# A change to a kernel

A Trainium2 kernel in raw Bass. Each change is traced through the code before it is run; then its result is given, and at the end why.

## The inputs

The reference program's inputs, by name, type and shape:

~~~text
x: float32 [4, 512, 256]
ctx_1024: float32 [4, 512, 256]
fside_BxSxS2_0: float32 [4, 512, 512]
mask_BxSxS2_ik1: int32 [4, 512, 512]
L0_attn_a_param: float32 [256]
L0_attn_w_in: float32 [8, 32, 32]
L0_attn_w_a: float32 [8, 32, 32]
L0_xattn_in_proj_w: float32 [768, 256]
L0_xattn_in_proj_b: float32 [768]
L0_xattn_out_w: float32 [256, 256]
L0_xattn_out_b: float32 [256]
L0_ffn_W_fc: float32 [1024, 256]
L0_ffn_b_fc: float32 [1024]
L0_ffn_A_fc: float32 [16, 256]
L0_ffn_B_fc: float32 [1024, 16]
L0_ffn_W_proj: float32 [256, 1024]
L0_ffn_b_proj: float32 [256]
L0_ffn_A_proj: float32 [16, 1024]
L0_ffn_B_proj: float32 [256, 16]
L1_attn_in_proj_weight: float32 [768, 256]
L1_attn_in_proj_bias: float32 [768]
L1_attn_out_proj_weight: float32 [256, 256]
L1_attn_out_proj_bias: float32 [256]
L1_xattn_wq_k: float32 [256, 256]
L1_xattn_wq_b: float32 [256]
L1_xattn_wk_k: float32 [256, 256]
L1_xattn_wk_b: float32 [256]
L1_xattn_wv_k: float32 [256, 256]
L1_xattn_wv_b: float32 [256]
L1_xattn_wo_k: float32 [256, 256]
L1_xattn_wo_b: float32 [256]
L1_ffn_g1: float32 [256]
L1_ffn_Wq: float32 [256, 256]
L1_ffn_Wdkv: float32 [256, 128]
L1_ffn_Wuk: float32 [128, 256]
L1_ffn_Wuv: float32 [128, 256]
L1_ffn_Wo: float32 [256, 256]
L1_ffn_g2: float32 [256]
L1_ffn_gate_w: float32 [256, 8]
L1_ffn_w1: float32 [8, 256, 512]
L1_ffn_w2: float32 [8, 512, 256]
~~~

## The kernel

This version passes the check below. Parts that the changes do not touch are left out, as marked.

~~~python
import concourse.bass as bass
from concourse import mybir
from contextlib import ExitStack
F32 = mybir.dt.float32
BF16 = mybir.dt.bfloat16
I32 = mybir.dt.int32
ALU = mybir.AluOpType
ACT = mybir.ActivationFunctionType
AX = mybir.AxisListType
P = 128
NB, S, D = 4, 512, 256
H, HD = 16, 16
NT = S // P
NC = D // P
G, J = 4, 4
# ... lines 16 to 19 left out
NE, EH = 8, 512
NH = EH // P
BANK = 512
QSCALE = 0.25
LN_EPS, RMS_EPS = 1e-5, 1e-6
# ... lines 25 to 58 left out
WINDOW, ALIBI, MASKED, CAUSAL = range(4)
STEPS = {WINDOW: 1, ALIBI: NT, MASKED: NT, CAUSAL: NT}
KINDS = (WINDOW, ALIBI, MASKED, CAUSAL)
# ... lines 62 to 66 left out
def steps_of(kind):
    n, out = STEPS[kind], []
    ahead = [("S", g, s, pair) for g in range(G) for s in range(n) for pair in range(2)]
    waiting = []
    def scores(count):
        for _ in range(min(count, len(ahead))):
            out.append(ahead.pop(0))
            _, g, s, pair = out[-1]
            tick()
            if (s, pair) == (n - 1, 1):
                out.append(("P", g, 0, 0))
                waiting.append([M_AFTER[kind], ("M", g, 0, 0)])
    def tick():
        for entry in waiting:
            entry[0] -= 1
        take(lambda count, entry: count <= 0)
    def take(due):
        for late in [w for w in waiting if due(*w)]:
            waiting.remove(late)
            out.append(late[1])
    def way_out(g):
        out.append(("C", g, 0, 0))
        waiting.append([R_AFTER[kind], ("R", g, 0, 0)])
        waiting.append([N_AFTER[kind], ("N", g, 0, 0)])
    scores(2 * n + LEAD[kind])
    for g in range(G):
        for s in range(n):
            for pair in range(2):
                take(lambda count, entry: entry[:2] == ("M", g))
                out.append(("T", g, s, pair))
                tick()
                scores(1)
            if s > 0:
                out.append(("V", g, s - 1, 0))
            elif g > 0:
                take(lambda count, entry: entry[1] < g - 1)
                out.append(("V", g - 1, n - 1, 0))
                way_out(g - 1)
            if kind == MASKED:
                out.append(("E", g, s, 0))
    take(lambda count, entry: True)
    out.append(("V", G - 1, n - 1, 0))
    way_out(G - 1)
    take(lambda count, entry: True)
    return out
LEAD = {WINDOW: 2, ALIBI: 4, MASKED: 4, CAUSAL: 4}
R_AFTER = {WINDOW: 2, ALIBI: 4, MASKED: 3, CAUSAL: 4}
N_AFTER = {WINDOW: 4, ALIBI: 8, MASKED: 6, CAUSAL: 8}
M_AFTER = {WINDOW: 1, ALIBI: 2, MASKED: 2, CAUSAL: 2}
EXPERT_WORK = [("up", 0, 0)]
for _e in range(NE):
    EXPERT_WORK += [("up", _e, m) for m in range(1, NH)]
    EXPERT_WORK += [("up", _e + 1, 0)] if _e + 1 < NE else []
    EXPERT_WORK += [("down", _e, m) for m in range(NT // 2)]
ITEMS = len(EXPERT_WORK)
ITEM_AT = {w: k for k, w in enumerate(EXPERT_WORK)}
EH_SLOTS = NH + 1
EXPERT_BANKS = (6, 7)
TAIL_BANKS = (6, 7, 0, 1)
def fill_plan():
    plan, at = {}, 0
    def put(place, n):
        nonlocal at
# ... lines 130 to 138 stand in the diff
        put(("project", a), FILL["project"])
        steps = steps_of(kind)
        for k, (what, g, s, pair) in enumerate(steps):
            put(("attend", a, k), 1 if (what, s, pair) in FILL["after"][kind] or (what, g) == ("N", G - 1) else 0)
        put(("norm", a), FILL["norm"])
        if a == 0:
            put("ffn_norm", FILL["norm"])
        if a == 2:
# ... lines 147 to 157 stand in the diff
        self.per_turn, self.once, self.name = per_turn, once, name
    def at(self, turn, count):
        return turn * self.per_turn + (self.once + count)
# ... lines 161 to 181 stand in the diff
        def sb(name, shape, dt=F32):
            return ctx.enter_context(nc.sbuf_tensor(name, shape, dt))
        def events(name, per_turn, once=0):
            return Events(ctx, nc, name, per_turn, once)
        pack = sb("pack", [P, PACK_COLS])
        const = sb("const", [P, CONST_COLS], BF16)
        x = sb("x", [P, NT, D])
        y = sb("y", [P, NT, D])
        xt = sb("xt", [P, NC, S])
# ... lines 191 to 197 left out
        big = sb("big", [P, 4 * J * S])
# ... lines 199 to 202 left out
        ht = sb("ht", [P, NC, S])
        eh = sb("eh", [P, EH_SLOTS, S])
        ys = sb("ys", [P, NT, D])
# ... lines 206 to 211 left out
        ve = sb("ve", [P, NT])
        rstd = sb("rstd", [P, NT])
# ... lines 214 to 217 left out
        half = sb("half", [P, NT])
        small = sb("small", [P, 24])
        logit = sb("logit", [P, 4, NT * NE])
        spare = sb("spare", [P, 88])
        comb = sb("comb", [P, NT, NE])
        gat = sb("gat", [P, 3, NT])
        ps = ctx.enter_context(nc.psum_tensor("ps", [P, 8 * BANK], F32))
        def bank(b, n=1):
            return ps[:, b * BANK:(b + n) * BANK]
# ... lines 227 to 231 left out
        def w(name):
            at, n = PACK_AT[name]
            return pack[:, at:at + n]
        def w3(name, a):
            return w(name).rearrange("p (a n) -> p a n", a=a)
# ... lines 237 to 254 left out
        rank = big[:, 7168:7168 + 2 * NT * NE * NE].rearrange("p (a n) -> p a n", a=2)
# ... lines 256 to 265 left out
        identf = w("ident")
# ... lines 267 to 275 left out
        s_loraused = events("lora_used", 0, 4)
        s_sp = events("softplus_exp", 0, 2)
        s_prep = events("weights_prepared", 0, 1)
        s_x = events("inputs_loaded", 16 * 2)
# ... lines 280 to 285 stand in the diff
        s_sq = events("decay_squared", 1)
        s_mult = events("step_ready", 1)
        s_rg = events("recurrence_done", 1)
        s_z = events("output_tile_ready", 6 * NT)
        s_var = events("variance_ready", 7)
        s_rstd = events("rstd_ready", 7)
        s_norm = events("normalised_tile", 7 * NT)
# ... lines 293 to 297 left out
        s_xtp = events("transposed", 6)
        s_xt = events("feature_major_ready", 6)
# ... lines 300 to 306 left out
        s_sum = events("latent_attention_added", 1)
# ... lines 308 to 330 left out
        s_router = events("router_ready", 1)
        s_dif = events("router_shifted", 1)
        s_rexp = events("router_exp", 1)
# ... lines 334 to 336 left out
        s_ss = events("squares_summed", 2)
        s_out = events("stored", 16)
# ... lines 339 to 342 left out
        def _(sp):
# ... lines 344 to 348 left out
            sp.dma_start(half[:, :], ins["half"]).then_inc(s_c.sem, 16)
# ... lines 350 to 357 left out
            def expert_items(turn, first, end):
                for k in range(first, end):
                    what, e, m = EXPERT_WORK[k]
                    if what == "up" and m == NH - 1 and e + 2 < NE:
                        sp.wait_ge(s_item.sem, s_item.prior(turn, k + 1))
                        weights_up(e + 2)
                    if what == "down" and m == NT // 2 - 1 and e + 2 < NE:
                        sp.wait_ge(s_item.sem, s_item.prior(turn, k + 1))
                        weights_down(e + 2)
            def store(turn, place):
                sp.wait_ge(s_final.sem, s_final.prior(turn, NT))
                sp.dma_start(place, ys[:, :, :]).then_inc(s_out.sem, 16)
            def sequence(turn, filled):
                def one(name):
                    return ins[name][bass.ds(turn, 1)].rearrange("a p n m -> (a p) n m")
                def fill(place):
                    if filled:
                        expert_items(turn, *PLAN[place])
                        if place == FINAL:
                            store(turn, o_out)
# ... lines 378 to 380 left out
                if filled:
                    o_out = out[bass.ds(turn - 1, 1)].rearrange("a p n m -> (a p) n m")
                g_in, m_in, mt_in = one("group"), one("mask"), one("mask_t")
                if filled:
                    sp.wait_ge(s_o.sem, s_o.prior(turn, 4 * G))
                sp.dma_start(xt[:, :, :], x_in).then_inc(s_x.sem, 16)
                sp.dma_start(ct[:, :, :], c_in).then_inc(s_x.sem, 16)
                if filled:
                    first_experts()
                weights(0)
                sp.dma_start(clamp, ins["clamp"]).then_inc(s_alibi.sem, 16)
# ... lines 392 to 400 stand in the diff
                        sp.wait_ge(s_z.sem, s_z.at(turn, NT * 2 * a))
                        weights(a + 1)
                    if kind == ALIBI:
# ... lines 404 to 440 left out
            sp.wait_ge(s_o.sem, s_o.prior(NB, 4 * G))
# ... lines 442 to 444 left out
            sp.wait_ge(s_out.sem, s_out.at(NB - 1, 16))
        @block.tensor
        def _(pe):
            def product(dst, lhs_rhs):
                for i, (lhs, rhs) in enumerate(lhs_rhs):
                    ins_ = pe.matmul(dst, lhs, rhs, start=(i == 0), stop=(i == len(lhs_rhs) - 1))
                return ins_
# ... lines 452 to 465 left out
            def expert_items(turn, first, end, ring):
                for k in range(first, end):
                    what, e, m = EXPERT_WORK[k]
                    dst = bank(ring[k % len(ring)])
                    if k >= len(ring):
                        pe.wait_ge(s_done.sem, s_done.prior(turn, k - len(ring) + 1))
                    if what == "up":
                        if m == 0:
                            pe.wait_ge(s_w1[e % 2].sem, s_w1[e % 2].prior(turn, 16 * (e // 2 + 1)))
                        i = product(dst, [(w1[:, e % 2, n, m * P:(m + 1) * P], ht[:, n, :]) for n in range(NC)])
                    else:
                        if m == 0:
                            pe.wait_ge(s_w2[e % 2].sem, s_w2[e % 2].prior(turn, 16 * (e // 2 + 1)))
                            pe.wait_ge(s_done.sem, s_done.prior(turn, ITEM_AT["up", e, NH - 1] + 1))
                        for t in (2 * m, 2 * m + 1):
                            i = product(dst[:, (t % 2) * D:(t % 2 + 1) * D],
# ... lines 482 to 500 stand in the diff
                        i = pe.transpose(ps[:, 4 * BANK + t * D + c * P:4 * BANK + t * D + (c + 1) * P],
                                         xt[:, c, t * P:(t + 1) * P], identf)
                    i.then_inc(s_z.sem, 1)
                fill("rg")
                def to_feature_major(n, norm, src):
                    for t in range(NT):
                        pe.wait_ge(s_norm.sem, s_norm.at(turn, NT * norm + t + 1))
                        for c in range(NC):
                            i = pe.transpose(ps[:, (2 + c) * BANK + t * P:(2 + c) * BANK + (t + 1) * P],
                                             src[:, t, c * P:(c + 1) * P], identf)
                    i.then_inc(s_xtp.sem, 1)
                    pe.wait_ge(s_xt.sem, s_xt.at(turn, n + 1))
                def project(a, q_src, kv_src, nk=NC):
# ... lines 514 to 525 left out
                def attend(a, kind):
# ... lines 527 to 532 left out
                    for k, (what, g, s, pair) in enumerate(steps_of(kind)):
                        if k:
                            fill(("attend", a, k - 1))
                        if what == "S":
                            for h in range(J * g + 2 * pair, J * g + 2 * pair + 2):
                                if score >= 2:
                                    pe.wait_ge(s_max.sem, s_max.at(turn, score - 1))
                                dst = bank(score % 2)
# ... lines 541 to 567 left out
                        elif what == "T":
                            pe.wait_ge(s_md.sem, s_md.at(turn, 16 * (G * a + g + 1)))
                            for n in (2 * pair, 2 * pair + 1):
# ... lines 571 to 573 left out
                                dst = bank(4 + key % 2)
# ... lines 575 to 627 left out
                def project_out(a):
                    wo = attention_weights(a)[3]
                    for groups in (range(G - 1), (G - 1,)):
                        pe.wait_ge(s_o.sem, s_o.at(turn, G * a + groups[-1] + 1))
                        for t in range(NT):
# ... lines 633 to 635 left out
                            if g == G - 1:
                                i.then_inc(s_z.sem, 1)
# ... lines 638 to 652 left out
                for t in range(NT):
                    i = product(ps[:, 4 * BANK + t * D:4 * BANK + (t + 1) * D],
                                [(hid[:, m, t * P:(t + 1) * P], proj[:, m, :]) for m in range(NF)])
                    i.then_inc(s_z.sem, 1)
# ... lines 657 to 668 left out
                attend(2, MASKED)
                project_out(2)
                fill("rms")
                to_feature_major(4, 5, y)
                product(bank(0), [(w3("m_lat", NC)[:, n, :], xt[:, n, :]) for n in range(NC)]).then_inc(s_lat.sem, 1)
                pe.wait_ge(s_latc.sem, s_latc.at(turn, 1))
                lat = ct[:, 0:1, :]
                fill(("xt", 3))
                project(3, xt, lat, nk=1)
# ... lines 678 to 691 stand in the diff
            step = Steps(s_act)
            act.wait_ge(s_sp.sem, 1)
            act.activation(small[:, 2:4], small[:, 0:2], ACT.Exp, scale=-1.0).then_inc(s_act.sem, step.one())
            act.wait_ge(s_act.sem, step.so_far())
            act.activation(small[:, 4:6], small[:, 2:4], ACT.Copy, bias=1.0).then_inc(s_act.sem, step.one())
# ... lines 697 to 699 left out
            def expert_items(turn, first, end, ring):
                for k in range(first, end):
                    what, e, m = EXPERT_WORK[k]
                    if what == "up":
# ... lines 704 to 715 stand in the diff
                for c in range(NC):
# ... lines 717 to 736 stand in the diff
                        for c in range(NC):
                            bias = b[:, c:c + 1] if b is not None else 0.0
                            i = act.activation(parts[:, o, 0, c, :], bank(2 * o + c), ACT.Identity, bias=bias, scale=scale)
                        i.then_inc(s_p[0].sem, 1)
                        for c in range(NC):
                            bias = b[:, c:c + 1] if b is not None else 0.0
                            i = act.activation(qk[:, o, c, :], bank(2 * o + c), ACT.Identity, bias=bias, scale=scale)
                        i.then_inc(s_f.sem, 1)
                def attend(a, kind):
                    key = J * QUADS_BEFORE[kind]
                    for k, (what, g, s, pair) in enumerate(steps_of(kind)):
# ... lines 748 to 755 left out
                        elif what == "C":
                            act.wait_ge(s_pv.sem, s_pv.at(turn, quad(kind, g, STEPS[kind] - 1) + 1))
                            act.activation(ot[:, g, :], bank(3), ACT.Copy).then_inc(s_oc.sem, 1)
                        elif what == "T":
# ... lines 760 to 764 left out
                            lo = s * P if kind == CAUSAL else 0
                            for n in (2 * pair, 2 * pair + 1):
                                act.wait_ge(s_t.sem, s_t.at(turn, key + 1))
                                act.activation(prob[:, slot, n, lo:S], bank(4 + key % 2)[:, lo:S], ACT.Exp)\
                                   .then_inc(s_exp.sem, 1)
# ... lines 770 to 775 stand in the diff
                attend(0, WINDOW)
                fill(("norm", 0))
                copy_xt(1)
                for m in range(NF):
                    act.wait_ge(s_h.sem, s_h.at(turn, m + 1))
                    act.activation(hid[:, m, :], bank(m % 4), ACT.Gelu, bias=w("fc_b")[:, m:m + 1]).then_inc(s_hc.sem, 1)
                fill("ffn_norm")
                copy_xt(2)
                fill(("xt", 1))
# ... lines 785 to 792 left out
                attend(2, MASKED)
                fill(("norm", 2))
                act.wait_ge(s_norm.sem, s_norm.at(turn, 5 * NT))
                squares().then_inc(s_ss.sem, 1)
                fill("rms")
                copy_xt(4)
                act.wait_ge(s_lat.sem, s_lat.at(turn, 1))
                act.activation(ct[:, 0, :], bank(0), ACT.Copy).then_inc(s_latc.sem, 1)
                fill(("xt", 3))
                split(3, None, None)
# ... lines 803 to 817 stand in the diff
            pool.memset(va[:, :, :, :].rearrange("p t h n -> p (t h n)"), 1.0).then_inc(s_set.sem, 1)
            pool.memset(ones[:, 0:HD], 0.0).then_inc(s_set.sem, 1)
            pool.memset(ones[:, HD:32], 1.0).then_inc(s_set.sem, 1)
# ... lines 821 to 823 left out
                pool.partition_all_reduce(small[:, 20 + n:21 + n], small[:, 18 + n:19 + n], P, RMAX)\
                    .then_inc(s_amaxall.sem, 1)
            pool.wait_ge(s_c.sem, 16 * 5)
# ... lines 827 to 833 stand in the diff
                def add_bias(n, name):
                    pool.wait_ge(s_xtp.sem, s_xtp.at(turn, n + 1))
                    pool.tensor_tensor(x[:, :, :], x[:, :, :], w(name).rearrange("p (a n) -> p a n", a=1)
                                       .to_broadcast([P, NT, D]), ALU.add).then_inc(s_bias.sem, 1)
                for n, name in enumerate(("l0_ob", "proj_b", "l1_ob", "x_ob")):
                    inverse_root(n)
                    add_bias(n, name)
                pool.wait_ge(s_side.sem, s_side.at(turn, 16 * 3))
                for g in range(G):
                    for s in range(NT):
# ... lines 844 to 847 left out
                        for n in range(2, J):
                            i = pool.tensor_tensor(prob[:, 2 + q_ % 2, n, :], prob[:, q_ % 2, n, :], grp[:, s, :], ALU.mult)
                        i.then_inc(s_pgp.sem, 1)
                inverse_root(4)
# ... lines 852 to 861 stand in the diff
            step = Steps(s_vec)
            dve.wait_ge(s_w.sem, 16)
            dve.wait_ge(s_set.sem, 4)
            ap = w("a_param")
            dve.tensor_scalar(small[:, 0:2], ap, -1.0, None, ALU.mult).then_inc(s_vec.sem, step.one())
            dve.wait_ge(s_vec.sem, step.so_far())
            dve.tensor_tensor(small[:, 0:2], small[:, 0:2], ap, ALU.max).then_inc(s_sp.sem, 1)
            for name, at in (("l0_qb", 8), ("l1_qb", 10), ("x_qb", 16)):
                dve.tensor_scalar(small[:, at:at + 2], w(name), QSCALE, None, ALU.mult).then_inc(s_vec.sem, step.one())
            for n, name in enumerate(("fc", "proj")):
# ... lines 872 to 875 left out
            dve.tensor_scalar(scale, scale, 1.0 / QMAX, None, ALU.mult).then_inc(s_vec.sem, step.one())
            dve.wait_ge(s_vec.sem, step.so_far())
            dve.reciprocal(inv, scale).then_inc(s_vec.sem, step.one())
            dve.wait_ge(s_vec.sem, step.so_far())
            for n, name in enumerate(("fc", "proj")):
                wt = w(name)
                dve.tensor_scalar(qtmp, wt, inv[:, n:n + 1], ROUND, ALU.mult, ALU.add).then_inc(s_vec.sem, step.one())
                dve.wait_ge(s_vec.sem, step.so_far())
                dve.tensor_scalar(qtmp, qtmp, -ROUND, QMAX, ALU.add, ALU.min).then_inc(s_vec.sem, step.one())
                dve.wait_ge(s_vec.sem, step.so_far())
                dve.tensor_scalar(qtmp, qtmp, -QMAX - 1.0, scale[:, n:n + 1], ALU.max, ALU.mult).then_inc(s_vec.sem, step.one())
                dve.wait_ge(s_vec.sem, step.so_far())
                dve.tensor_tensor(qtmp, qtmp, wt, ALU.subtract).then_inc(s_vec.sem, step.one())
                dve.wait_ge(s_vec.sem, step.so_far())
                dve.tensor_tensor(wt, wt, qtmp, ALU.add).then_inc(s_vec.sem, step.one())
                dve.wait_ge(s_vec.sem, step.so_far())
                dve.wait_ge(s_lora.sem, n + 1)
                dve.scalar_tensor_tensor(wt, bank(4 * n, 4), LORA_SCALING, wt, ALU.mult, ALU.add).then_inc(s_vec.sem, step.one())
            dve.wait_ge(s_act.sem, ACT_ONCE)
            e_, u_, l_ = small[:, 2:4], small[:, 4:6], small[:, 6:8]
            dve.tensor_scalar(u_, u_, -1.0, 1e-30, ALU.add, ALU.add).then_inc(s_vec.sem, step.one())
            dve.tensor_scalar(l_, l_, 1e-30, None, ALU.add).then_inc(s_vec.sem, step.one())
            dve.wait_ge(s_vec.sem, step.so_far())
            dve.reciprocal(u_, u_).then_inc(s_vec.sem, step.one())
            dve.wait_ge(s_vec.sem, step.so_far())
            dve.tensor_tensor(l_, l_, u_, ALU.mult).then_inc(s_vec.sem, step.one())
            dve.wait_ge(s_vec.sem, step.so_far())
            dve.tensor_tensor(l_, l_, e_, ALU.mult).then_inc(s_vec.sem, step.one())
            dve.tensor_scalar(small[:, 12:14], ap, 0.0, None, ALU.max).then_inc(s_vec.sem, step.one())
            dve.wait_ge(s_vec.sem, step.so_far())
            dve.tensor_tensor(l_, l_, small[:, 12:14], ALU.add).then_inc(s_vec.sem, step.one())
            dve.wait_ge(s_vec.sem, step.so_far())
            dve.tensor_scalar(small[:, 12:14], l_, -4.0, None, ALU.mult).then_inc(s_prep.sem, 1)
            carried = []
            def carry():
                dve.memset(spare[:, len(carried):len(carried) + 1], 0.0)
                carried.append(0)
            def expert_item(turn, k, ring):
                what, e, m = EXPERT_WORK[k]
                src = bank(ring[k % len(ring)])
                if what == "up":
                    slot = eh[:, (NH * e + m) % EH_SLOTS, :]
                    dve.wait_ge(s_th.sem, s_th.prior(turn, NH * e + m + 1))
                    dve.scalar_tensor_tensor(slot, slot, 1.0, src, ALU.add, ALU.mult).then_inc(s_done.sem, 1)
                else:
                    dve.wait_ge(s_item.sem, s_item.prior(turn, k + 1))
                    if e:
                        dve.wait_ge(s_done.sem, s_done.prior(turn, ITEM_AT["down", e - 1, m] + 1))
# ... lines 924 to 927 left out
            def final_norm(turn):
                dve.wait_ge(s_done.sem, s_done.prior(turn, ITEMS))
                for t in range(NT):
                    dve.bn_stats(fstats[:, t, :], ys[:, t, :]).then_inc(s_fstat.sem, 1)
                dve.wait_ge(s_fstat.sem, s_fstat.prior(turn, NT))
                carry()
                for t in range(NT):
                    dve.bn_aggr(fmv[:, t, :], fstats[:, t, :]).then_inc(s_fmv.sem, 1)
                dve.wait_ge(s_fmv.sem, s_fmv.prior(turn, NT))
                dve.tensor_scalar(fve[:, :], fmv[:, :, 1], LN_EPS, None, ALU.add).then_inc(s_fvar.sem, 1)
                dve.wait_ge(s_frstd.sem, s_frstd.prior(turn, 1))
# ... lines 939 to 944 stand in the diff
                todo = list(range(ITEMS))
                def fill(place):
                    if not filled:
                        return
                    first, end = PLAN[place]
                    while todo and todo[0] < (end if place in CATCH_UP else first):
# ... lines 951 to 966 stand in the diff
                for c in range(NC):
# ... lines 968 to 975 stand in the diff
                    carry()
                    for t in range(NT):
# ... lines 978 to 988 stand in the diff
                        if zi and t == 0:
                            dve.wait_ge(s_bias.sem, s_bias.at(turn, zi))
                        if zi:
# ... lines 992 to 1001 stand in the diff
                           .then_inc(s_norm.sem, 1)
                def split(a, vb):
                    for o in range(2):
                        f = qk[:, o, :, :]
                        dve.wait_ge(s_f.sem, s_f.at(turn, 2 * a + o + 1))
                        dve.tensor_tensor(f, f, parts[:, o, 0, :, :], ALU.subtract).then_inc(s_vec.sem, step.one())
# ... lines 1008 to 1010 left out
                        dve.tensor_tensor(parts[:, o, 2, :, :], f, parts[:, o, 1, :, :], ALU.subtract)\
# ... lines 1012 to 1022 left out
                def attend(a, kind):
                    score = J * QUADS_BEFORE[kind]
                    for k, (what, g, s, pair) in enumerate(steps_of(kind)):
                        if k:
                            fill(("attend", a, k - 1))
                        if what == "S":
                            for n in (2 * pair, 2 * pair + 1):
# ... lines 1030 to 1032 left out
                                src = bank(score % 2)
# ... lines 1034 to 1043 left out
                        elif what == "P":
                            m, p3 = mx[:, g, :, :], mp[:, g, :, :, :]
                            dve.wait_ge(s_max.sem, s_max.at(turn, J * (QUADS_BEFORE[kind] + (g + 1) * STEPS[kind])))
                            dve.tensor_scalar(p3[:, :, 0, :], m, -1.0, None, ALU.mult).then_inc(s_vec.sem, step.one())
                            dve.wait_ge(s_vec.sem, step.so_far())
                            dve.scalar_tensor_tensor(mr[:, :, :], m, -1.0, p3[:, :, 0, :], ALU.mult, ALU.subtract).then_inc(s_vec.sem, step.one())
# ... lines 1050 to 1052 left out
                            dve.tensor_tensor(p3[:, :, 2, :], mr[:, :, :], p3[:, :, 1, :], ALU.subtract).then_inc(s_mp.sem, 1)
                        elif what == "E":
# ... lines 1055 to 1061 left out
                            for n in range(2):
                                i = dve.tensor_tensor(prob[:, 2 + slot, n, :], prob[:, slot, n, :], grp[:, s, :], ALU.mult)
                            i.then_inc(s_pg.sem, 1)
                        elif what == "R":
                            dve.wait_ge(s_sum_in.sem, s_sum_in.at(turn, 16 * (G * a + g + 1)))
                            dve.reciprocal(sums[:, :], sums[:, :]).then_inc(s_rc.sem, 1)
                        elif what == "N":
                            dve.wait_ge(s_rc_in.sem, s_rc_in.at(turn, 16 * (G * a + g + 1)))
                            carry()
                            dve.stream_shuffle(rinv, xt[:, 1, :], [HD] * 32).then_inc(s_vec.sem, step.one())
# ... lines 1072 to 1093 stand in the diff
                dve.wait_ge(s_vec.sem, step.so_far())
                fill(("xt", 2))
# ... lines 1096 to 1164 stand in the diff
def by_heads(np, v):
    a = v.reshape(v.shape[:-1] + (H // NC, NC, HD))
    return np.ascontiguousarray(np.moveaxis(a, (-3, -2, -1), (-1, -3, -2))).reshape(v.shape)
def lay_out(np, i):
    def rows(m):
        return np.ascontiguousarray(m.reshape(m.shape[0] // P, P, -1).transpose(1, 0, 2)).reshape(P, -1)
    def padded(m):
        out = np.zeros((G, J, 32, D), np.float32)
        out[:, :, 0:HD] = m.reshape(G, J, HD, D)
        return np.ascontiguousarray(out.reshape(G, P, D).transpose(1, 0, 2)).reshape(P, G * D)
# ... lines 1175 to 1207 left out
    half = np.zeros((P, D), np.float32)
# ... lines 1209 to 1234 left out
    one = np.ones((3, H, S), bf16)
# ... lines 1236 to 1259 left out
~~~

## The check

Each version is built for the chip and then run in the instruction-level simulator with its race detector on. The run must end, and the outputs must be finite and agree with the reference within bounds. A version can fail by a data race, a semaphore race, a deadlock, NaN or inf, wrong values, a read of memory that it has not written, or a refusal by the build. The simulator fills memory that was never written with NaN and refuses most reads of bytes that still belong to an earlier tile. The race detector takes semaphore waits and drains, with what follows from them, as order. Queue order serves between TensorE's matmuls and transposes, except in the row-tile case below; on another engine it does not order a compute instruction's write after an earlier compute instruction's read, whatever the distance. It also counts as data races, when nothing orders them, two engines on one PSUM bank and 32-partition quadrant, reads included; two matmuls from different row tiles of one tiling mode into one bank and quadrant; and two Pool instructions in which different Q7 cores both read or both write the same 16 partitions, the cores being counted from each operand's start partition. A wait on an engine's compute instruction covers its earlier compute instructions. Most reads of SBUF or PSUM bytes last written under another tensor's name are refused, padding included.

## Change 1, to the kernel above

~~~diff
--- before.py
+++ after.py
@@ -130,9 +130,7 @@
         n = min(n, ITEMS - at)
         plan[place] = (at, at + n)
         at += n
-    put("load", FILL["load"])
     put("gates", FILL["gates"])
-    put("decay", FILL["decay"])
     put("rg", FILL["norm"])
     for a, kind in enumerate(KINDS):
         put(("xt", a), FILL["xt"])
@@ -147,11 +145,11 @@
             put("rms", FILL["norm"])
     final = next(place for place, (_, end) in plan.items() if end == ITEMS)
     return plan, final
-FILL = {"load": 0, "gates": 2, "decay": 2, "norm": 1, "xt": 0, "project": 3,
+FILL = {"gates": 2, "norm": 2, "xt": 0, "project": 3,
         "after": {WINDOW: (("V", 0, 0),), ALIBI: (("V", 1, 0), ("V", 3, 0)), MASKED: (("V", 0, 0), ("V", 2, 0)), CAUSAL: (("V", 1, 0),)}}
 PLAN, FINAL = fill_plan()
 assert FINAL[0] in ("attend", "project") and FINAL[1] == 3, FINAL
-CATCH_UP = {"load", "gates", FINAL} | {(what, a) for what in ("xt", "project") for a in range(len(KINDS))}
+CATCH_UP = {FINAL} | {(what, a) for what in ("xt", "project") for a in range(len(KINDS))}
 class Events:
     def __init__(self, ctx, nc, name, per_turn, once=0):
         self.sem = ctx.enter_context(nc.semaphore(name))
@@ -161,21 +159,24 @@
     def prior(self, turn, count):
         return turn * self.per_turn + (self.once + count - self.per_turn)
 class Steps:
-    def __init__(self, counted):
-        self.counted, self.count, self.turn = counted, 0, None
+    def __init__(self, counted, late=False):
+        self.counted, self.late, self.count, self.turn = counted, late, 0, None
     def one(self):
         self.count += 1
         return 1
     def so_far(self):
-        return self.count if self.turn is None else self.counted.at(self.turn, self.count)
+        if self.turn is None:
+            return self.count
+        return (self.counted.prior if self.late else self.counted.at)(self.turn, self.count)
     def begin(self, turn):
         if self.turn is None:
             assert self.count == self.counted.once, (self.counted.name, "once", self.count)
         self.count, self.turn = 0, turn
     def end(self):
         assert self.count == self.counted.per_turn, (self.counted.name, "per turn", self.count)
-VECTOR_ONCE, VECTOR_TURN = 25, 161
+VECTOR_ONCE, VECTOR_TURN = 25, 134
 ACT_ONCE, ACT_TURN = 3, 1
+TAIL_TURN = 27
 def decoder(nc, ins, out):
     ctx = ExitStack()
     with ctx:
@@ -280,6 +281,7 @@
         s_alibi = events("alibi_loaded", 16 * 2)
         s_side = events("group_and_mask_loaded", 16 * 3)
         s_vec = events("vector_steps", VECTOR_TURN, VECTOR_ONCE)
+        s_tail = events("vector_steps_of_tail", TAIL_TURN)
         s_act = events("scalar_steps", ACT_TURN, ACT_ONCE)
         s_gates = events("gates_ready", 1)
         s_decay = events("decay_ready", 1)
@@ -392,9 +394,7 @@
                 if filled:
                     sp.wait_ge(s_z.sem, s_z.prior(turn, 6 * NT))
                 weights(1)
-                fill("load")
                 fill("gates")
-                fill("decay")
                 fill("rg")
                 for a, kind in enumerate(KINDS):
                     if kind in (ALIBI, MASKED):
@@ -482,19 +482,31 @@
                                         [(eh[:, (NH * e + n) % EH_SLOTS, t * P:(t + 1) * P], w2[:, e % 2, n, :])
                                          for n in range(NH)])
                     i.then_inc(s_item.sem, 1)
+            def tail(turn):
+                for t in range(NT):
+                    pe.wait_ge(s_norm.sem, s_norm.prior(turn, NT * 6 + t + 1))
+                    for c in range(NC):
+                        i = pe.transpose(ps[:, (6 + c) * BANK + t * P:(6 + c) * BANK + (t + 1) * P],
+                                         y[:, t, c * P:(c + 1) * P], identf)
+                i.then_inc(s_xtp.sem, 1)
+                router = w3("router", NC)
+                pe.wait_ge(s_xt.sem, s_xt.prior(turn, 6))
+                for t in range(NT):
+                    i = product(bank(0)[:, t * NE:(t + 1) * NE], [(ht[:, n, t * P:(t + 1) * P], router[:, n, :]) for n in range(NC)])
+                i.then_inc(s_router.sem, 1)
             def sequence(turn, filled):
                 def fill(place):
                     if filled:
                         expert_items(turn, *PLAN[place], EXPERT_BANKS)
-                fill("load")
                 gates = w("gates").rearrange("p (g c n) -> p g c n", g=2, c=NC)
                 pe.wait_ge(s_x.sem, s_x.at(turn, 16 * 2))
                 for g in range(2):
                     for c in range(NC):
                         i = pe.matmul(bank(2 * g + c), gates[:, g, c, :], xt[:, c, :], start=True, stop=True)
                 i.then_inc(s_gates.sem, 1)
+                if filled:
+                    tail(turn)
                 fill("gates")
-                fill("decay")
                 pe.wait_ge(s_rg.sem, s_rg.at(turn, 1))
                 for t in range(NT):
                     for c in range(NC):
@@ -678,14 +690,10 @@
                 fill(("project", 3))
                 attend(3, CAUSAL)
                 project_out(3)
-                to_feature_major(5, 6, y)
-                router = w3("router", NC)
-                for t in range(NT):
-                    i = product(bank(4)[:, t * NE:(t + 1) * NE], [(ht[:, n, t * P:(t + 1) * P], router[:, n, :]) for n in range(NC)])
-                i.then_inc(s_router.sem, 1)
             sequence(0, False)
             with pe.Fori(1, NB) as turn:
                 sequence(turn, True)
+            tail(NB)
             expert_items(NB, 0, ITEMS, TAIL_BANKS)
         @block.scalar
         def _(act):
@@ -704,12 +712,26 @@
                         act.wait_ge(s_item.sem, s_item.prior(turn, k + 1))
                         act.activation(eh[:, (NH * e + m) % EH_SLOTS, :], bank(ring[k % len(ring)]), ACT.Tanh, scale=0.5)\
                            .then_inc(s_th.sem, 1)
+            def squares():
+                for t in range(NT):
+                    i = act.activation(big[:, 6144 + t * D:6144 + (t + 1) * D], x[:, t, :], ACT.Square, accum_out=ve[:, t:t + 1])
+                return i
+            def tail_squares(turn):
+                act.wait_ge(s_sum.sem, s_sum.prior(turn, 1))
+                squares().then_inc(s_ss.sem, 1)
+            def tail_copy(turn):
+                act.wait_ge(s_xtp.sem, s_xtp.prior(turn, 6))
+                act.activation(ht[:, :, :].rearrange("p c s -> p (c s)"), bank(6, 2), ACT.Copy).then_inc(s_xt.sem, 1)
+            def tail_exp(turn):
+                act.wait_ge(s_dif.sem, s_dif.prior(turn, 1))
+                act.activation(logit[:, 2, :], logit[:, 1, :], ACT.Exp).then_inc(s_rexp.sem, 1)
             def sequence(turn, filled):
                 step.begin(turn)
                 def fill(place):
                     if filled:
                         expert_items(turn, *PLAN[place], EXPERT_BANKS)
-                fill("load")
+                if filled:
+                    tail_squares(turn)
                 act.wait_ge(s_gates.sem, s_gates.at(turn, 1))
                 act.activation(tg.rearrange("p g c s -> p (g c s)"), bank(0, 4), ACT.Tanh, scale=0.5).then_inc(s_act.sem, step.one())
                 act.wait_ge(s_act.sem, step.so_far())
@@ -717,20 +739,17 @@
                     i = act.activation(dec[:, c, :], tg[:, 1, c, :], ACT.Exp, bias=small[:, 12 + c:13 + c],
                                        scale=small[:, 12 + c:13 + c])
                 i.then_inc(s_decay.sem, 1)
-                fill("gates")
+                if filled:
+                    tail_copy(turn)
                 act.wait_ge(s_sq.sem, s_sq.at(turn, 1))
                 for c in range(NC):
                     i = act.activation(stp[:, c, :], stp[:, c, :], ACT.Sqrt, bias=small[:, 14:15], scale=-0.25)
                 i.then_inc(s_mult.sem, 1)
-                fill("decay")
+                fill("gates")
                 fill("rg")
-                def copy_xt(n, dst=xt):
+                def copy_xt(n):
                     act.wait_ge(s_xtp.sem, s_xtp.at(turn, n + 1))
-                    act.activation(dst[:, :, :].rearrange("p c s -> p (c s)"), bank(2, 2), ACT.Copy).then_inc(s_xt.sem, 1)
-                def squares():
-                    for t in range(NT):
-                        i = act.activation(big[:, 6144 + t * D:6144 + (t + 1) * D], x[:, t, :], ACT.Square, accum_out=ve[:, t:t + 1])
-                    return i
+                    act.activation(xt[:, :, :].rearrange("p c s -> p (c s)"), bank(2, 2), ACT.Copy).then_inc(s_xt.sem, 1)
                 def split(a, qb, kb):
                     for o, (b, scale) in enumerate(((qb, QSCALE), (kb, 1.0))):
                         act.wait_ge(s_proj.sem, s_proj.at(turn, 3 * a + o + 1))
@@ -770,6 +789,8 @@
                                 key += 1
                     fill(("attend", a, k))
                 copy_xt(0)
+                if filled:
+                    tail_exp(turn)
                 fill(("xt", 0))
                 split(0, small[:, 8:10], w("l0_kb"))
                 fill(("project", 0))
@@ -803,15 +824,13 @@
                 fill(("project", 3))
                 attend(3, CAUSAL)
                 fill(("norm", 3))
-                act.wait_ge(s_sum.sem, s_sum.at(turn, 1))
-                squares().then_inc(s_ss.sem, 1)
-                copy_xt(5, ht)
-                act.wait_ge(s_dif.sem, s_dif.at(turn, 1))
-                act.activation(logit[:, 2, :], logit[:, 1, :], ACT.Exp).then_inc(s_rexp.sem, 1)
                 step.end()
             sequence(0, False)
             with act.Fori(1, NB) as turn:
                 sequence(turn, True)
+            tail_squares(NB)
+            tail_copy(NB)
+            tail_exp(NB)
             expert_items(NB, 0, ITEMS, TAIL_BANKS)
         @block.gpsimd
         def _(pool):
@@ -827,7 +846,12 @@
             def final_inverse_root(turn):
                 pool.wait_ge(s_fvar.sem, s_fvar.prior(turn, 1))
                 pool.tensor_tensor(frstd[:, :], fve[:, :], half[:, :], ALU.pow).then_inc(s_frstd.sem, 1)
+            def tail(turn):
+                pool.wait_ge(s_var.sem, s_var.prior(turn, 7))
+                pool.tensor_tensor(rstd[:, :], ve[:, :], half[:, :], ALU.pow).then_inc(s_rstd.sem, 1)
             def sequence(turn, filled):
+                if filled:
+                    tail(turn)
                 def inverse_root(n):
                     pool.wait_ge(s_var.sem, s_var.at(turn, n + 1))
                     pool.tensor_tensor(rstd[:, :], ve[:, :], half[:, :], ALU.pow).then_inc(s_rstd.sem, 1)
@@ -852,10 +876,10 @@
                 inverse_root(5)
                 if filled:
                     final_inverse_root(turn)
-                inverse_root(6)
             sequence(0, False)
             with pool.Fori(1, NB) as turn:
                 sequence(turn, True)
+            tail(NB)
             final_inverse_root(NB)
         @block.vector
         def _(dve):
@@ -939,6 +963,65 @@
                 for t in range(NT):
                     dve.tensor_scalar(ys[:, t, :], ys[:, t, :], fmv[:, t, 0:1], frstd[:, t:t + 1],
                                       ALU.subtract, ALU.mult).then_inc(s_final.sem, 1)
+            def z(t):
+                return ps[:, 4 * BANK + t * D:4 * BANK + (t + 1) * D]
+            tail = Steps(s_tail, late=True)
+            def tail_norm(turn):
+                tail.begin(turn)
+                for t in range(NT):
+                    if t % 2 == 0:
+                        dve.wait_ge(s_z.sem, s_z.prior(turn, NT * 5 + t + 2))
+                    dve.scalar_tensor_tensor(ys[:, t, :], x[:, t, :], 2.0, z(t), ALU.mult, ALU.add).then_inc(s_tail.sem, tail.one())
+                dve.wait_ge(s_tail.sem, tail.so_far())
+                for t in range(NT):
+                    i = dve.tensor_tensor(x[:, t, :], z(t), x[:, t, :], ALU.add)
+                i.then_inc(s_sum.sem, 1)
+                dve.wait_ge(s_ss.sem, s_ss.prior(turn, 2))
+                dve.tensor_scalar(ve[:, :], ve[:, :], 1.0 / D, RMS_EPS, ALU.mult, ALU.add).then_inc(s_var.sem, 1)
+                dve.wait_ge(s_rstd.sem, s_rstd.prior(turn, 7))
+                for t in range(NT):
+                    dve.scalar_tensor_tensor(y[:, t, :], x[:, t, :], rstd[:, t:t + 1], w("g2"), ALU.mult, ALU.mult)\
+                       .then_inc(s_norm.sem, 1)
+            def tail_logits(turn):
+                dve.wait_ge(s_router.sem, s_router.prior(turn, 1))
+                dve.tensor_copy(logit[:, 0, :], bank(0)[:, 0:NT * NE]).then_inc(s_tail.sem, tail.one())
+            def tail_router(turn):
+                lg, ld, le, lr = (logit[:, i, :] for i in range(4))
+                te = "p (t e) -> p t e"
+                dve.wait_ge(s_tail.sem, tail.so_far())
+                dve.tensor_reduce(gat[:, 0, :], lg.rearrange(te, t=NT), AX.X, ALU.max).then_inc(s_tail.sem, tail.one())
+                l3 = lg.rearrange(te, t=NT)
+                dve.wait_ge(s_tail.sem, tail.so_far())
+                for t in range(NT):
+                    i = dve.tensor_scalar(ld[:, t * NE:(t + 1) * NE], lg[:, t * NE:(t + 1) * NE], gat[:, 0, t:t + 1], None,
+                                          ALU.subtract)
+                i.then_inc(s_dif.sem, 1)
+                for t in range(NT):
+                    other = l3[:, t:t + 1, :].to_broadcast([P, NE, NE])
+                    own = l3[:, t, :].rearrange("p (e a) -> p e a", a=1).to_broadcast([P, NE, NE])
+                    for i, op in enumerate((ALU.is_gt, ALU.is_equal)):
+                        dve.tensor_tensor(rank[:, i, t * NE * NE:(t + 1) * NE * NE].rearrange("p (e f) -> p e f", e=NE),
+                                                    other, own, op).then_inc(s_tail.sem, tail.one())
+                dve.wait_ge(s_tail.sem, tail.so_far())
+                for t in range(NT):
+                    r1 = rank[:, 1, t * NE * NE:(t + 1) * NE * NE]
+                    dve.tensor_tensor(r1, r1, w("before"), ALU.mult).then_inc(s_tail.sem, tail.one())
+                dve.wait_ge(s_tail.sem, tail.so_far())
+                dve.tensor_tensor(rank[:, 0, :], rank[:, 0, :], rank[:, 1, :], ALU.add).then_inc(s_tail.sem, tail.one())
+                dve.wait_ge(s_tail.sem, tail.so_far())
+                dve.tensor_reduce(lr, rank[:, 0, :].rearrange("p (a f) -> p a f", f=NE), AX.X, ALU.add).then_inc(s_tail.sem, tail.one())
+                dve.wait_ge(s_tail.sem, tail.so_far())
+                dve.wait_ge(s_rexp.sem, s_rexp.prior(turn, 1))
+                dve.scalar_tensor_tensor(lr, lr, 2.0, le, ALU.is_lt, ALU.mult).then_inc(s_tail.sem, tail.one())
+                dve.wait_ge(s_tail.sem, tail.so_far())
+                dve.tensor_reduce(gat[:, 1, :], lr.rearrange(te, t=NT), AX.X, ALU.add).then_inc(s_tail.sem, tail.one())
+                dve.wait_ge(s_tail.sem, tail.so_far())
+                dve.reciprocal(gat[:, 2, :], gat[:, 1, :]).then_inc(s_tail.sem, tail.one())
+                dve.wait_ge(s_tail.sem, tail.so_far())
+                for t in range(NT):
+                    dve.tensor_scalar(comb[:, t, :], lr[:, t * NE:(t + 1) * NE], gat[:, 2, t:t + 1], 0.5, ALU.mult, ALU.mult).then_inc(s_tail.sem, tail.one())
+                dve.wait_ge(s_tail.sem, tail.so_far())
+                tail.end()
             def sequence(turn, filled):
                 step.begin(turn)
                 carried.clear()
@@ -951,16 +1034,17 @@
                         expert_item(turn, todo.pop(0), EXPERT_BANKS)
                     if place == FINAL:
                         final_norm(turn)
-                fill("load")
-                def z(t):
-                    return ps[:, 4 * BANK + t * D:4 * BANK + (t + 1) * D]
+                    if place == ("attend", 3, len(steps_of(CAUSAL)) - 1):
+                        dve.wait_ge(s_out.sem, s_out.prior(turn, 16))
+                        carry()
+                if filled:
+                    tail_norm(turn)
                 dve.wait_ge(s_decay.sem, s_decay.at(turn, 1))
                 dve.tensor_tensor(stp, dec, dec, ALU.mult).then_inc(s_vec.sem, step.one())
                 dve.wait_ge(s_vec.sem, step.so_far())
                 dve.tensor_scalar(stp, stp, 1.0, None, ALU.min).then_inc(s_sq.sem, 1)
                 dve.scalar_tensor_tensor(gx, tg[:, 0, :, :], 1.0, xt[:, :, :], ALU.add, ALU.mult).then_inc(s_vec.sem, step.one())
                 dve.wait_ge(s_vec.sem, step.so_far())
-                fill("gates")
                 dve.wait_ge(s_mult.sem, s_mult.at(turn, 1))
                 dve.tensor_tensor(gx, gx, stp, ALU.mult).then_inc(s_vec.sem, step.one())
                 dve.wait_ge(s_vec.sem, step.so_far())
@@ -968,8 +1052,7 @@
                     dve.tensor_tensor_scan(st[:, c, :], dec[:, c, :], gx[:, c, :], 0.0, ALU.mult, ALU.add).then_inc(s_vec.sem, step.one())
                 dve.wait_ge(s_vec.sem, step.so_far())
                 dve.tensor_tensor(xt[:, :, :], xt[:, :, :], st, ALU.add).then_inc(s_rg.sem, 1)
-                fill("decay")
-                def moments(n, src):
+                def moments(n, src, place):
                     for t in range(NT):
                         dve.bn_stats(stats[:, t, :], src(t)).then_inc(s_vec.sem, step.one())
                     dve.wait_ge(s_vec.sem, step.so_far())
@@ -978,11 +1061,12 @@
                         dve.bn_aggr(mv[:, t, :], stats[:, t, :]).then_inc(s_vec.sem, step.one())
                     dve.wait_ge(s_vec.sem, step.so_far())
                     dve.tensor_scalar(ve[:, :], mv[:, :, 1], LN_EPS, None, ALU.add).then_inc(s_var.sem, 1)
+                    fill(place)
                     dve.wait_ge(s_rstd.sem, s_rstd.at(turn, n + 1))
                     for t in range(NT):
                         dve.tensor_scalar(x[:, t, :], src(t), mv[:, t, 0:1], rstd[:, t:t + 1],
                                           ALU.subtract, ALU.mult).then_inc(s_norm.sem, 1)
-                def layer_norm(n, zi):
+                def layer_norm(n, zi, place):
                     for t in range(NT):
                         if t % 2 == 0:
                             dve.wait_ge(s_z.sem, s_z.at(turn, NT * zi + t + 2))
@@ -992,10 +1076,11 @@
                             dve.tensor_tensor(y[:, t, :], z(t), x[:, t, :], ALU.add).then_inc(s_vec.sem, step.one())
                     if zi:
                         dve.wait_ge(s_vec.sem, step.so_far())
-                    moments(n, (lambda t: y[:, t, :]) if zi else z)
-                def rms_norm(n, k, gain):
+                    moments(n, (lambda t: y[:, t, :]) if zi else z, place)
+                def rms_norm(n, k, gain, place):
                     dve.wait_ge(s_ss.sem, s_ss.at(turn, k + 1))
                     dve.tensor_scalar(ve[:, :], ve[:, :], 1.0 / D, RMS_EPS, ALU.mult, ALU.add).then_inc(s_var.sem, 1)
+                    fill(place)
                     dve.wait_ge(s_rstd.sem, s_rstd.at(turn, n + 1))
                     for t in range(NT):
                         dve.scalar_tensor_tensor(y[:, t, :], x[:, t, :], rstd[:, t:t + 1], w(gain), ALU.mult, ALU.mult)\
@@ -1072,22 +1157,22 @@
                             dve.wait_ge(s_vec.sem, step.so_far())
                             dve.tensor_tensor(ot[:, g, :], ot[:, g, :], rinv, ALU.mult).then_inc(s_o.sem, 1)
                     fill(("attend", a, k))
-                layer_norm(0, 0)
-                fill("rg")
+                if filled:
+                    tail_logits(turn)
+                layer_norm(0, 0, "rg")
+                if filled:
+                    tail_router(turn)
                 fill(("xt", 0))
                 split(0, "l0_vb")
                 fill(("project", 0))
                 attend(0, WINDOW)
-                layer_norm(1, 1)
-                fill(("norm", 0))
-                layer_norm(2, 2)
-                fill("ffn_norm")
+                layer_norm(1, 1, ("norm", 0))
+                layer_norm(2, 2, "ffn_norm")
                 fill(("xt", 1))
                 split(1, "l1_vb")
                 fill(("project", 1))
                 attend(1, ALIBI)
-                layer_norm(3, 3)
-                fill(("norm", 1))
+                layer_norm(3, 3, ("norm", 1))
                 dve.wait_ge(s_side.sem, s_side.at(turn, 16 * 2))
                 dve.tensor_scalar(neg, neg.bitcast(I32), -NEG, NEG, ALU.mult, ALU.add).then_inc(s_vec.sem, step.one())
                 dve.tensor_scalar(negt, grp.bitcast(I32), -NEG, NEG, ALU.mult, ALU.add).then_inc(s_negt.sem, 1)
@@ -1096,69 +1181,21 @@
                 split(2, "x_vb")
                 fill(("project", 2))
                 attend(2, MASKED)
-                layer_norm(4, 4)
-                fill(("norm", 2))
-                rms_norm(5, 0, "g1")
-                fill("rms")
+                layer_norm(4, 4, ("norm", 2))
+                rms_norm(5, 0, "g1", "rms")
                 fill(("xt", 3))
                 split(3, None)
                 fill(("project", 3))
                 attend(3, CAUSAL)
-                if filled:
-                    dve.wait_ge(s_out.sem, s_out.prior(turn, 16))
-                for t in range(NT):
-                    if t % 2 == 0:
-                        dve.wait_ge(s_z.sem, s_z.at(turn, NT * 5 + t + 2))
-                    dve.scalar_tensor_tensor(ys[:, t, :], x[:, t, :], 2.0, z(t), ALU.mult, ALU.add).then_inc(s_vec.sem, step.one())
-                dve.wait_ge(s_vec.sem, step.so_far())
-                for t in range(NT):
-                    i = dve.tensor_tensor(x[:, t, :], z(t), x[:, t, :], ALU.add)
-                i.then_inc(s_sum.sem, 1)
-                rms_norm(6, 1, "g2")
-                fill(("norm", 3))
-                lg, ld, le, lr = (logit[:, i, :] for i in range(4))
-                te = "p (t e) -> p t e"
-                dve.wait_ge(s_router.sem, s_router.at(turn, 1))
-                dve.tensor_copy(lg, bank(4)[:, 0:NT * NE]).then_inc(s_vec.sem, step.one())
-                dve.wait_ge(s_vec.sem, step.so_far())
-                dve.tensor_reduce(gat[:, 0, :], lg.rearrange(te, t=NT), AX.X, ALU.max).then_inc(s_vec.sem, step.one())
-                l3 = lg.rearrange(te, t=NT)
-                dve.wait_ge(s_vec.sem, step.so_far())
-                for t in range(NT):
-                    i = dve.tensor_scalar(ld[:, t * NE:(t + 1) * NE], lg[:, t * NE:(t + 1) * NE], gat[:, 0, t:t + 1], None,
-                                          ALU.subtract)
-                i.then_inc(s_dif.sem, 1)
-                for t in range(NT):
-                    other = l3[:, t:t + 1, :].to_broadcast([P, NE, NE])
-                    own = l3[:, t, :].rearrange("p (e a) -> p e a", a=1).to_broadcast([P, NE, NE])
-                    for i, op in enumerate((ALU.is_gt, ALU.is_equal)):
-                        dve.tensor_tensor(rank[:, i, t * NE * NE:(t + 1) * NE * NE].rearrange("p (e f) -> p e f", e=NE),
-                                                    other, own, op).then_inc(s_vec.sem, step.one())
-                dve.wait_ge(s_vec.sem, step.so_far())
-                for t in range(NT):
-                    r1 = rank[:, 1, t * NE * NE:(t + 1) * NE * NE]
-                    dve.tensor_tensor(r1, r1, w("before"), ALU.mult).then_inc(s_vec.sem, step.one())
-                dve.wait_ge(s_vec.sem, step.so_far())
-                dve.tensor_tensor(rank[:, 0, :], rank[:, 0, :], rank[:, 1, :], ALU.add).then_inc(s_vec.sem, step.one())
-                dve.wait_ge(s_vec.sem, step.so_far())
-                dve.tensor_reduce(lr, rank[:, 0, :].rearrange("p (a f) -> p a f", f=NE), AX.X, ALU.add).then_inc(s_vec.sem, step.one())
-                dve.wait_ge(s_vec.sem, step.so_far())
-                dve.wait_ge(s_rexp.sem, s_rexp.at(turn, 1))
-                dve.scalar_tensor_tensor(lr, lr, 2.0, le, ALU.is_lt, ALU.mult).then_inc(s_vec.sem, step.one())
-                dve.wait_ge(s_vec.sem, step.so_far())
-                dve.tensor_reduce(gat[:, 1, :], lr.rearrange(te, t=NT), AX.X, ALU.add).then_inc(s_vec.sem, step.one())
-                dve.wait_ge(s_vec.sem, step.so_far())
-                dve.reciprocal(gat[:, 2, :], gat[:, 1, :]).then_inc(s_vec.sem, step.one())
-                dve.wait_ge(s_vec.sem, step.so_far())
-                for t in range(NT):
-                    dve.tensor_scalar(comb[:, t, :], lr[:, t * NE:(t + 1) * NE], gat[:, 2, t:t + 1], 0.5, ALU.mult, ALU.mult).then_inc(s_vec.sem, step.one())
-                dve.wait_ge(s_vec.sem, step.so_far())
                 assert not filled or not todo
                 step.end()
             sequence(0, False)
             with dve.Fori(1, NB) as turn:
                 sequence(turn, True)
             carried.clear()
+            tail_norm(NB)
+            tail_logits(NB)
+            tail_router(NB)
             for k in range(ITEMS):
                 expert_item(NB, k, TAIL_BANKS)
             final_norm(NB)
~~~

### Trace

1. Hunks in order.
 - Fill plan: places "load" and "decay" dropped, norm places take 2 items, CATCH_UP shrinks.
 - `Steps` gains `late`; VECTOR_TURN 161 to 134; TAIL_TURN 27; new semaphore `s_tail`.
 - SP: two empty or removed fills.
 - PE: `tail(turn)` transposes y into banks 6 and 7, then puts the router in `bank(0)`. It is called after the gate matmuls, and once as `tail(NB)` before the last expert items.
 - ACT: `tail_squares`, `tail_copy` (banks 6 and 7 to ht), `tail_exp`.
 - Pool: `tail` does the seventh inverse root.
 - DVE: `tail_norm`, `tail_logits`, `tail_router`; fills move inside the norms; the `s_out` wait moves into the last attend(3) fill.

2. Plan count. EXPERT_WORK holds 8*(4+2) = 48 items. gates 2 and rg 2 give 4; a=0 adds 3, then V four times plus the last N, 5, then norm 2 and ffn_norm 2: 16. ALIBI adds 3+9+2: 30. MASKED adds 3+9+2+2: 46. Project 3 takes the last 2: 48. FINAL is ("project", 3), so the assert holds. Per step counts in the tail: 4 (ys) + 1 (copy) + 1 + 8 + 4 + 1 + 1 + 1 + 1 + 1 + 4 = 27, and 161 - 27 = 134. Both `end()` asserts agree with the printed changes. At turn 1, `s_tail.prior(1, c)` = 27 + c - 27 = c, as needed.

3. Can two items per norm place stall PE? For a place [first, first+2), item first+1 waits for `s_done` = first. DVE's `fill(place)` inside `moments` processes items below first before it waits for `s_rstd`. At "rg": PE items 2 and 3 wait for done 1 and 2, while DVE does items 0 and 1 after the transposed tiles arrive. At "rms": items 44 and 45 need done 43 and 44, while DVE finishes items up to 43. No cycle shows.

4. Is comb written before a down item reads it? Items are up(0,0..3), up(1,0), down(0,0), down(0,1). Item 5 is the first down and sits in ("project", 0). DVE runs `tail_router` after `layer_norm(0, ...)` and before `fill(("xt", 0))`; only items 0 and 1 come earlier. It closes.

5. Tail dependency chain in the loop. DVE waits for `s_z.prior(turn, NT*5+t+2)` (22 and 24 at turn 1), then signals `s_sum`. ACT squares and signals `s_ss`. DVE signals `s_var`, Pool's tail signals `s_rstd`, DVE normalises and signals `s_norm` up to 28. PE, having issued the gate matmuls, transposes and signals `s_xtp`; ACT, after tanh and decay, copies and signals `s_xt`; PE runs the router. DVE meanwhile waits only for `s_decay`, which needs no tail work. `tail_exp` waits for `s_dif`, issued after layer_norm(0), and ACT has by then done `copy_xt(0)`. No engine waits on itself through another.

6. Reuse of x, y, ve and ys in the loop. Could `moments(0)` write x while DVE's own tail norm still reads it? DVE waits for `s_mult`; ACT signals it after `tail_copy`, which waits for `s_xtp`, and PE signals that after all four `s_norm` waits. It is ordered. ve is protected by `s_ss` and `s_rstd`. ys is written by `tail_norm` after the moved wait `s_out.prior(turn, 16)`, 16 at turn 1, and the store sits at project 3, before that wait.

7. Banks 6 and 7. The previous expert results are read by DVE before it issues `s_norm`, so the transposes come later. Item 0 of "gates" writes bank 6 after PE's `pe.wait_ge(s_xt.sem, s_xt.prior(turn, 6))`, which covers ACT's copy out of `bank(6, 2)`. It closes, in the loop and for NB alike.

8. Bank 0 in the loop. ACT's tanh reads banks 0 to 3 before `tail_copy`, so PE's `s_xt` wait covers it before the router write. DVE reads with `dve.tensor_copy(logit[:, 0, :], bank(0)[:, 0:NT * NE])`. PE's next bank-0 user is project(0), behind `to_feature_major`, whose `s_norm` comes from DVE after `tail_logits`. Items use EXPERT_BANKS = (6, 7). Ordered.

9. Bank 0 in the epilogue. PE runs `tail(NB)` and then `expert_items(NB, 0, ITEMS, TAIL_BANKS)` with TAIL_BANKS = (6, 7, 0, 1). By hand:
 - tail(NB): `i = product(bank(0)[:, t * NE:(t + 1) * NE], ...)` for t = 0 to 3, then `i.then_inc(s_router.sem, 1)`.
 - k=0: bank 6, up(0,0), m = 0, waits for `s_w1`, a weight load by SP.
 - k=1: bank 7, m = 1, no wait.
 - k=2: `ring[2]` = 0, so dst is `bank(0)`. `if k >= len(ring)` is 2 >= 4, false. what is "up" and m = 2, so there is no `s_w1` wait. The matmul writes columns 0 to 511 of bank 0.
 
 DVE's `tail_logits(NB)` waits for `s_router.prior(NB, 1)` and reads columns 0 to 31 of bank 0. Does anything hold k=2 until that read ends? PE's last wait on another compute engine before k=2 is `s_xt` at the top of the router, before the router itself. `s_w1` is a load whose landing cannot depend on a copy that waits for a later router. The first `s_done` wait is at k=4, too late. `s_router` orders only PE's write before DVE's read, not that read before PE's next write.

10. Could the distance of two items serve as an order? No: DVE and PE have independent instruction streams that, as the Trainium skill's architecture overview states, synchronise only through semaphores. The PSUM page adds that a TensorE write and a VectorE read on one bank and quadrant at once is a PSUM_COLLISION. Here both touch all 128 partitions of bank 0. The replaced code put the router in `bank(4)`, outside TAIL_BANKS, so the same ring start had no pending reader.

11. Bank 1 at k=3: its earlier users are attend(3) scores, read by DVE before the last `s_o` that project_out(3) waits for, so it adds nothing. Operand legality: Pool's tail uses SBUF only, and fp32 transposes write fp32 PSUM. The layout of tg, dec and the other gate buffers relative to `big[:, 6144:7168]` and rank is left out; the verdict does not use it. The number of `carry()` columns is also partly left out.

12. Weighing: the in-loop handover closes at each printed wait, and the build counts agree. The epilogue leaves the read of the router logits in bank 0 unordered against expert item 2's write to the same bank. The missing edge exists on every schedule, so the race detector should report a data race; wrong logits would only be a possible consequence. The forecast is a data race.

Verdict before the run: it fails with a data race (chance of passing: 4 in 100).

### Result

The version failed with a data race.

~~~text
PsumBankConflict: PSUM bank conflict (core 0): DVE READ(ps) and the earlier PE WRITE(ps) both use PSUM bank 0, partitions 0-31, and nothing orders them: the earlier instruction is PE instruction #7194 and engine DVE is only synchronized with PE instructions through #7188.
Prior Instruction I-6289 :  PE Matmult out=[dt.float32@ps_set:[[4096, 128], [1, 512]]] in=[dt.float32@ht_set+512:[[1024, 128], [1, 512]], dt.float32@w1_set+768:[[2048, 128], [1, 128]]] start_tensor_calc=False stop_tensor_calc=True tile_size=(128, 128) tile_position=(0, 0)  update:S[expert_product]++1
Current Instruction I-12063 : DVE TensorCopy wait:S[router_ready]>=4 out=[dt.float32@logit_set:[[128, 128], [1, 32]]] in=[dt.float32@ps_set:[[4096, 128], [1, 32]]]  update:S[vector_steps_of_tail]++1
~~~

## Trying a fix

Step 9 found it: PE instruction #7194, at offset `w1_set+768` (n = 1, m = 2), is item k=2, unordered against DVE's TensorCopy of bank 0. PE needs a wait for that copy, tail step NT + 1, between items 1 and 2; the loop is ordered (step 8).

~~~diff
--- before.py
+++ after.py
@@ -695,5 +695,7 @@
                 sequence(turn, True)
             tail(NB)
-            expert_items(NB, 0, ITEMS, TAIL_BANKS)
+            expert_items(NB, 0, 2, TAIL_BANKS)
+            pe.wait_ge(s_tail.sem, s_tail.prior(NB, NT + 1))
+            expert_items(NB, 2, ITEMS, TAIL_BANKS)
         @block.scalar
         def _(act):
~~~

The wait asks for 4 * 27 + 5 - 27 = 86, reached exactly by the logits copy. The next increment of `s_tail` follows DVE's own wait for 86, so it should not race. The copy needs only the router, which PE issued earlier, so no deadlock should arise. The ring index stays k. The risk is a race hidden by this first one, such as an overlap in the left-out layout of `big`. Chance of passing: 84 in 100.

The patched version passed the check.

The run confirms that, with the wait for 86, no check reports a race and the epilogue ends without deadlock; the patched version was not run on a chip. The patch cures the fault: item 2's write now follows the logits copy. It gives up only the overlap of items from 2 on with that copy, since `tail(NB)` on PE already waits for the tiles of `tail_norm`; the router stays in `bank(0)`, and items 0 and 1 stay free of the wait.

## Why change 1 failed

The deciding rule is that two engines on one PSUM bank and 32-partition quadrant need an order between them, in both directions: from write to read, and from read to the next write. It comes from the Trainium skill's PSUM page and the check's message. Before the change the router's `bank(4)` was in no expert ring, so item 2 met no pending reader. A chip could be harmed too, if the two accesses overlap or swap: that page gives `PSUM_COLLISION`, with wrong data for colliding reads, and a write that lands first replaces the logits (not run).

The trace in hindsight. Step 9 decided it. The recount confirms 48 items, the place ends 4, 16, 30, 46 and 48, and 27 tail steps. Step 5 is false in "DVE meanwhile waits only for `s_decay`, which needs no tail work": DVE next waits for `s_mult`, which ACT signals after `tail_copy`, as step 6 itself says. `s_decay` needs tail work as well: ACT signals it after `tail_squares`, which waits for `s_sum`. No cycle follows, since `s_sum` and all four tail `s_norm` increments are issued before. Step 9's claim that the `s_w1` load cannot depend on the copy rested on SP lines left out; the failing run settles that the edge is missing. As to step 11's bank 1, in the patched version item 3 stands behind the new wait too, which also covers DVE's earlier reads.

To carry over. When a product moves to another PSUM bank and now runs just before a bank ring starts, walk the first trips of the ring that skip the reuse wait, and check that each bank's last access by another engine, read or write, is ordered before them. Do this for the epilogue's ring as well as the loop's.
